# A change to a kernel

A Trainium2 kernel in raw Bass. Each change is traced through the code before it is run; then its result is given, and at the end why.

## The kernel

This version passes the check below. Parts that the changes do not touch are left out, as marked.

~~~python
from contextlib import ExitStack
import concourse.bass as bass
from concourse import mybir
F32 = mybir.dt.float32
F32R = mybir.dt.float32r
BF16 = mybir.dt.bfloat16
I32 = mybir.dt.int32
ALU = mybir.AluOpType
ACT = mybir.ActivationFunctionType
AX_X = mybir.AxisListType.X
P = 128
OPEN_TOKENS = (40, 91, 123)
CLOSE_TOKENS = (41, 93, 125)
EMB_SCALE = 0.15
EPS = 1e-5
ABSENT = -1e30
def level_tower(nc, x, emb, Wq, bq, Wk, bk, Wv, bv, Wo, bo, W1, b1, W2, b2, out):
    B, S = x.shape
    L, D = emb.shape
    KVD = Wk.shape[1]
    HD = 16
    KV = KVD // HD
    G = D // HD // KV
    F = W1.shape[0]
    KC = D // P
    FC = F // P
    BG = P // L
    NG = B // BG
    HALF = NG // 2
    H2 = G // 2
    GB = BG * KV
    RH = HALF * P
    VW = KVD + KV
# ... lines 34 to 36 left out
    with ctx:
        def sb(name, shape, dt=F32):
            return ctx.enter_context(nc.sbuf_tensor(name, shape, dt))
        def sem(name):
            return ctx.enter_context(nc.semaphore(name))
        pswt = [ctx.enter_context(nc.psum_tensor(f"pswt{i}", [P, 512], F32)) for i in range(2)]
        psmisc = [ctx.enter_context(nc.psum_tensor(f"psmisc{i}", [P, 512], F32)) for i in range(2)]
        psg = [ctx.enter_context(nc.psum_tensor(f"psg{i}", [P, 512], F32)) for i in range(NG)]
# ... lines 45 to 55 stand in the diff
        bo_bc = sb("bo_bc", [P, D])
        b2_bc = sb("b2_bc", [P, D])
        b1c = sb("b1c", [P, FC])
        w1 = sb("w1", [P, FC, D])
# ... lines 60 to 66 stand in the diff
        bm = sb("bm", [P, BG])
        km = sb("km", [P, KV])
        pidx = sb("pidx", [P, 1], I32)
        pint = sb("pint", [P, 3], I32)
# ... lines 71 to 80 stand in the diff
        oh = sb("oh", [P, NG, S], F32R)
        cnt = sb("cnt", [P, NG])
        neg = sb("neg", [P, NG], BF16)
# ... lines 84 to 92 stand in the diff
        rs1 = sb("rs1", [P, 1])
        xn1 = sb("xn1", [P, D])
        xT1 = sb("xT1", [P, KC, P])
        qs = sb("qs", [P, P], F32R)
        ktm = sb("ktm", [P, P])
# ... lines 98 to 103 stand in the diff
        ms = sb("ms", [64, NG, P], F32R)
        et = sb("et", [P, NG, BG, P])
        rec = sb("rec", [P, NG, GB])
# ... lines 107 to 112 left out
        ve2 = sb("ve2", [P, NG])
        rs2 = sb("rs2", [P, NG])
        xn2 = sb("xn2", [P, NG, D])
# ... lines 116 to 125 stand in the diff
        hr = sb("hr", [P, NHB, RH])
        hh = sb("hh", [P, NHB, RH], F32R)
# ... lines 128 to 132 left out
        d_tok, d_emb, d_wq, d_wk, d_wv, d_bq, d_bk, d_bv = (sem("d_" + n) for n in "tok emb wq wk wv bq bk bv".split())
        d_bo, d_b1, d_b2 = (sem("d_" + n) for n in "bo b1 b2".split())
        d_w1 = [sem(f"d_w1_{i}") for i in range(2)]
        d_w2 = [sem(f"d_w2_{i}") for i in range(2)]
        d_wo = [sem(f"d_wo_{i}") for i in range(4)]
        d_out = sem("d_out")
        c_ones = sem("c_ones")
        c_iota = sem("c_iota")
        c_misc = sem("c_misc")
        c_pnum = sem("c_pnum")
        c_ident = sem("c_ident")
        c_sel = sem("c_sel")
        c_bm = sem("c_bm")
# ... lines 146 to 152 stand in the diff
        v_cnt = sem("v_cnt")
        v_neg = sem("v_neg")
# ... lines 155 to 163 stand in the diff
        g_rs1 = sem("g_rs1")
        v_xn1 = sem("v_xn1")
        p_xT1 = sem("p_xT1")
        a_xT1 = sem("a_xT1")
        p_k = sem("p_k")
        p_q = sem("p_q")
        p_v = sem("p_v")
        v_ktm = sem("v_ktm")
        v_khi = sem("v_khi")
        v_klo = sem("v_klo")
# ... lines 174 to 182 stand in the diff
        p_mt = sem("p_mt")
        a_ms = sem("a_ms")
# ... lines 185 to 187 left out
        a_exp = sem("a_exp")
# ... lines 189 to 199 left out
        g_rs2 = sem("g_rs2")
        v_xn2 = sem("v_xn2")
# ... lines 202 to 209 stand in the diff
        p_wt = sem("p_wt")
        a_wt = sem("a_wt")
        p_f1 = sem("p_f1")
        a_hr = sem("a_hr")
# ... lines 214 to 224 left out
        w1_rows = W1.rearrange("(p j) d -> p j d", j=FC)
        w2_rows = W2.rearrange("(c p) f -> p c f", p=P)
        wo_rows = Wo.rearrange("(k a e d) n -> a e k d n", k=KV, a=2, e=H2)
# ... lines 228 to 238 stand in the diff
            for i in range(2):
                sp.dma_start(w2[:, i, :], w2_rows[:, i, :]).then_inc(d_w2[i], 16)
# ... lines 241 to 251 left out
        def _(pool):
            nc.gpsimd.memset(sc0[:], 0.0).then_inc(c_scan, 1)
            nc.gpsimd.memset(sc1[:], 0.0).then_inc(c_scan, 1)
            pool.wait_ge(c_scan, 2)
# ... lines 256 to 279 stand in the diff
                nc.gpsimd.tensor_tensor(rs2[:, g:g + 1], ve2[:, g:g + 1], mhalf[:], ALU.pow).then_inc(g_rs2, 1)
# ... lines 281 to 307 stand in the diff
                j = 2 * (u % 4)
                if u < 4:
                    nc.scalar.activation(w1T[:, j:j + 2, :, :].rearrange("p j k f -> p (j k f)"), src, ACT.Copy).then_inc(a_wt, 1)
                else:
                    nc.scalar.activation(w2T[:, j:j + 2, :].rearrange("p j d -> p (j d)"), src, ACT.Copy).then_inc(a_wt, 1)
            def max_out(g):
                act.wait_ge(p_mt, g + 1)
# ... lines 315 to 325 stand in the diff
                for a in range(2):
                    dst = cT[64 * a:64 * a + 64, g].rearrange("p e b l -> p b e l")
                    nc.scalar.activation(dst, src[:, a], ACT.Copy).then_inc(a_cT, 1)
            def x_hi(g):
                act.wait_ge(p_xT2, g + 1)
                nc.scalar.activation(xhi[:, :, g, :], psg[g][:, 0:KC * P].rearrange("p (k n) -> p k n", k=KC),
                                     ACT.Copy).then_inc(a_xhi, 1)
            def hidden(h, j):
                n = h * FC + j
                act.wait_ge(p_f1, n + 1)
                if n == 0:
                    act.wait_ge(d_b1, 16)
                if n >= NHB:
                    act.wait_ge(v_hl, n - NHB + 1)
                nc.scalar.activation(hr[:, n % NHB, :], pswt[n % 2][:, 0:RH], ACT.Relu, bias=b1c[:, j:j + 1]).then_inc(a_hr, 1)
            def result(g):
                for b in range(2):
# ... lines 343 to 380 stand in the diff
            hidden(1, 4)
            hidden(1, 5)
            result(1)
            hidden(1, 6)
            hidden(1, 7)
            result(2)
            result(3)
# ... lines 388 to 484 stand in the diff
                    dve.wait_ge(c_misc, 2)
                V.tensor_reduce(mx[:, g, :], psg[g][:, :].rearrange("p (n l) -> p n l", l=L), AX_X, ALU.max).then_inc(v_mx, 1)
                dve.wait_ge(v_mx, g + 1)
                V.tensor_copy(mxr[:, g, 0:GB], mx[:, g, :]).then_inc(v_mhi, 1)
                dve.wait_ge(v_mhi, g + 1)
                V.tensor_tensor(mxr[:, g, 32:32 + GB], mx[:, g, :], mxr[:, g, 0:GB].bitcast(F32), ALU.subtract).then_inc(v_mlo, 1)
            def normalise(g):
                dve.wait_ge(p_ctx, g + 1)
                src = psg[g][:, 0:BG * VW].rearrange("p (b v) -> p b v", b=BG)
                V.reciprocal(rec[:, g, :].rearrange("p (b k) -> p b k", b=BG), src[:, :, KVD:VW]).then_inc(v_rec, 1)
                dve.wait_ge(v_rec, g + 1)
                V.tensor_tensor(cn[:, g, :].rearrange("p (b k d) -> p b k d", b=BG, k=KV),
# ... lines 497 to 506 stand in the diff
                dve.wait_ge(v_st2, g + 1)
                V.bn_aggr(mv2[:, g, :], st2[:, g, :]).then_inc(v_mv2, 1)
                dve.wait_ge(v_mv2, g + 1)
                V.tensor_scalar(ve2[:, g:g + 1], mv2[:, g, 1:2], EPS, None, ALU.add).then_inc(v_ve2, 1)
            def norm_rows(g):
                dve.wait_ge(g_rs2, g + 1)
                V.tensor_scalar(xn2[:, g, :], hq[:, g, :], mv2[:, g, 0:1], rs2[:, g:g + 1], ALU.subtract, ALU.mult).then_inc(v_xn2, 1)
# ... lines 514 to 517 left out
            def hidden_split(h, j):
                n = h * FC + j
                dve.wait_ge(a_hr, n + 1)
                if n >= NHB:
                    dve.wait_ge(p_f2, n - NHB + 1)
                V.tensor_copy(hh[:, n % NHB, :], hr[:, n % NHB, :]).then_inc(v_hh, 1)
                dve.wait_ge(v_hh, n + 1)
                V.tensor_tensor(hl[:, n % NHB, :], hr[:, n % NHB, :], hh[:, n % NHB, :].bitcast(F32), ALU.subtract).then_inc(v_hl, 1)
            def final_rows(g):
# ... lines 527 to 535 left out
                V.tensor_tensor(flo[:, g, :], fin[:, g, :], fhi[:, g, :].bitcast(F32), ALU.subtract).then_inc(v_flo, 1)
            def result(g):
                for b in range(2, BG):
                    dve.wait_ge(p_out, g * BG + b + 1)
                    ins = V.tensor_copy(osb[:, g, b, :], psg[b][:, 0:D])
# ... lines 541 to 585 stand in the diff
            for j in range(1, 4):
                hidden_split(1, j)
            result(0)
            hidden_split(1, 4)
            hidden_split(1, 5)
            result(1)
# ... lines 592 to 605 stand in the diff
            pe.wait_ge(v_lev, 1)
# ... lines 607 to 647 stand in the diff
                   identb[:].rearrange("p (b l) -> p b l", b=BG).unsqueeze(2).to_broadcast([P, BG, KV, L]),
                   start=False, stop=True).then_inc(p_s, 1)
            def max_t(g):
# ... lines 651 to 659 stand in the diff
                rhs = qs[:].unsqueeze(1).to_broadcast([P, BG, P])
                mm(psg[g][:, :], khi[:], rhs, start=True, stop=False)
                mm(psg[g][:, :], klo[:], rhs, start=False, stop=True)
                pe.wait_ge(a_ms, g + 1)
                pe.wait_ge(c_sel, 2)
                for b in range(BG):
                    ins = mm(psg[g][:, b * P:(b + 1) * P], sel4[:, b * P:(b + 1) * P], ms[:, g, :], start=False, stop=True,
# ... lines 667 to 676 stand in the diff
                for b in range(BG):
                    ins = nc.tensor.transpose(psg[g][0:64, b * P:(b + 1) * P], cn[:, g, b * KVD:(b + 1) * KVD], identf[:])
                ins.then_inc(p_cT, 1)
            def out_proj(g):
                pe.wait_ge(a_cT, 2 * (g + 1))
                if g == 0:
                    for i in range(4):
                        pe.wait_ge(d_wo[i], 16)
                for e in range(H2):
                    ins = mm(psg[g][:, 0:D], cT[:, g, e].rearrange("p b l -> p (b l)"), wo[:, e, :], start=(e == 0), stop=(e == H2 - 1))
                ins.then_inc(p_wo, 1)
            def rows_t(g):
                pe.wait_ge(v_xn2, g + 1)
                for k in range(KC):
# ... lines 691 to 729 stand in the diff
                        ins = mm(pswt[n % 2][:, 0:RH], w1T[:, j, k, :], part[:, k, HALF * h:HALF * (h + 1), :].rearrange("p g n -> p (g n)"),
                                 start=(m == 0 and k == 0), stop=(m == 1 and k == KC - 1))
                ins.then_inc(p_f1, 1)
            def ffn2(h, j):
                n = h * FC + j
                pe.wait_ge(v_hl, n + 1)
# ... lines 736 to 742 stand in the diff
                    for m, part in enumerate((hh, hl)):
                        ins = mm(psmisc[r][:, 0:D], part[:, n % NHB, r * P:(r + 1) * P], w2T[:, j, :],
                                 start=(j == 0 and m == 0), stop=(j == FC - 1 and m == 1))
# ... lines 746 to 748 left out
            def spread(g):
                pe.wait_ge(v_flo, g + 1)
                if g == 0:
                    pe.wait_ge(v_xlo, NG)
                for b in range(BG):
                    if g > 0:
                        pe.wait_ge((a_out, v_out)[b // 2], g)
# ... lines 756 to 823 stand in the diff
_INS = ["x", "L0_tok_level_emb", "L0_attn_Wq", "L0_attn_bq", "L0_attn_Wk", "L0_attn_bk", "L0_attn_Wv", "L0_attn_bv",
# ... lines 825 to 841 left out
~~~

## The check

Each version is built for the chip and then run in the instruction-level simulator with its race detector on. The run must end, and the outputs must be finite and agree with the reference within bounds. A version can fail by a data race, a semaphore race, a deadlock, NaN or inf, wrong values, a read of memory that it has not written, or a refusal by the build. The simulator fills memory that was never written with NaN and refuses most reads of bytes that still belong to an earlier tile.

## Change 1, to the kernel above

~~~diff
--- before.py
+++ after.py
@@ -45,11 +45,11 @@
         tok = sb("tok", [B, S], I32)
         emb4 = sb("emb4", [P, D])
         wq = sb("wq", [P, KC, D])
-        wqh = sb("wqh", [P, KC, G, 2, KVD])
+        wqh = sb("wqh", [P, KC, G, KVD])
         wk = sb("wk", [P, KC, 2, KVD])
         wv = sb("wv", [P, KC, KVD])
         brow = sb("brow", [1, D])
-        bqr = sb("bqr", [1, G, 2, KVD])
+        bqr = sb("bqr", [1, G, KVD])
         bkr = sb("bkr", [1, 2, KVD])
         bvr = sb("bvr", [1, KVD])
         wo = sb("wo", [P, H2, D])
@@ -60,7 +60,6 @@
         w2 = sb("w2", [P, KC, F])
         identf = sb("identf", [P, P])
         identb = sb("identb", [P, P], BF16)
-        nidentb = sb("nidentb", [P, P], BF16)
         ones = sb("ones", [P, P])
         sel4 = sb("sel4", [64, 512], F32R)
         selb = sb("selb", [B, 512], BF16)
@@ -71,10 +70,12 @@
         pnum = sb("pnum", [P, 3])
         ridx = sb("ridx", [P, P], I32)
         rmod = sb("rmod", [P, P], I32)
-        jdx = sb("jdx", [P, 512], I32)
+        jdx = sb("jdx", [P, GB], I32)
+        warm = sb("warm", [P, 512], BF16)
+        tiny = sb("tiny", [1, 2])
         rep = sb("rep", [P, P], BF16)
         mhalf = sb("mhalf", [P, 1])
-        cmp = sb("cmp", [B, 5, S])
+        cmp = sb("cmp", [B, 7, S])
         sc0 = sb("sc0", [B, 2 * S])
         sc1 = sb("sc1", [B, 2 * S])
         lev = sb("lev", [B, 2 * S], BF16)
@@ -84,9 +85,6 @@
         cb = sb("cb", [P, NG, BG], BF16)
         cpos = sb("cpos", [P, B])
         cabs = sb("cabs", [P, B])
-        lnc0 = sb("lnc0", [P, B])
-        lnc = sb("lnc", [P, B])
-        h0 = sb("h0", [P, D])
         st1 = sb("st1", [P, 6])
         mv1 = sb("mv1", [P, 2])
         ve1 = sb("ve1", [P, 1])
@@ -98,6 +96,7 @@
         khi = sb("khi", [P, P], F32R)
         klo = sb("klo", [P, P], F32R)
         vo = sb("vo", [P, VW])
+        voc = sb("voc", [P, B, VW])
         eb = sb("eb", [P, D])
         mx = sb("mx", [P, NG, GB])
         mxr = sb("mxr", [P, NG, 64], F32R)
@@ -116,10 +115,10 @@
         xhi = sb("xhi", [P, KC, NG, P], F32R)
         xlo = sb("xlo", [P, KC, NG, P], F32R)
         asum = sb("asum", [P, 4])
-        ascr = sb("ascr", [P, 1024])
-        thr = sb("thr", [P, 4])
-        tpos = sb("tpos", [P, 2, 2048], BF16)
-        tneg = sb("tneg", [P, 2, 2048], BF16)
+        thr = sb("thr", [P, 2])
+        aw = sb("aw", [P, 2, 2048])
+        sg = sb("sg", [P, 2, 2048], BF16)
+        tern = sb("tern", [P, 2, 2048], BF16)
         w1T = sb("w1T", [P, FC, KC, P], F32R)
         w2T = sb("w2T", [P, FC, D], F32R)
         NHB = 3
@@ -146,7 +145,11 @@
         c_mod = sem("c_mod")
         c_rep = sem("c_rep")
         c_scan = sem("c_scan")
-        v_delta = sem("v_delta")
+        v_warm = sem("v_warm")
+        a_table = sem("a_table")
+        v_cmp = sem("v_cmp")
+        v_pair = sem("v_pair")
+        v_sum = sem("v_sum")
         v_lev = sem("v_lev")
         p_lev = sem("p_lev")
         v_oh = sem("v_oh")
@@ -155,9 +158,6 @@
         v_cb = sem("v_cb")
         p_cnt = sem("p_cnt")
         v_cpos = sem("v_cpos")
-        a_ln = sem("a_ln")
-        v_lnc = sem("v_lnc")
-        v_h0 = sem("v_h0")
         v_st1 = sem("v_st1")
         v_mv1 = sem("v_mv1")
         v_ve1 = sem("v_ve1")
@@ -174,9 +174,9 @@
         v_qhi = sem("v_qhi")
         v_qs = sem("v_qs")
         v_vo = sem("v_vo")
-        g_eb = sem("g_eb")
-        g_bqr = sem("g_bqr")
-        g_wqh = sem("g_wqh")
+        v_eb = sem("v_eb")
+        g_voc = sem("g_voc")
+        a_bqr = sem("a_bqr")
         a_wqh = sem("a_wqh")
         p_s = sem("p_s")
         v_mx = sem("v_mx")
@@ -202,8 +202,8 @@
         p_xT2 = sem("p_xT2")
         a_xhi = sem("a_xhi")
         v_xlo = sem("v_xlo")
-        v_abs = sem("v_abs")
         a_abs = sem("a_abs")
+        a_sgn = sem("a_sgn")
         p_gam = [sem(f"p_gam{i}") for i in range(2)]
         v_thr = sem("v_thr")
         v_tern = sem("v_tern")
@@ -228,11 +228,7 @@
         @block.sync
         def _(sp):
             sp.dma_start(tok[:], x).then_inc(d_tok, 16)
-            sp.dma_start(emb4[:], emb.unsqueeze(0).to_broadcast([BG, L, D])).then_inc(d_emb, 16)
-            for r in range(2):
-                sp.dma_start(wk[:, :, r, :], Wk.rearrange("(c p) n -> p c n", p=P)).then_inc(d_wk, 16)
             sp.dma_start(wq[:], Wq.rearrange("(c p) n -> p c n", p=P)).then_inc(d_wq, 16)
-            sp.dma_start(wv[:], Wv.rearrange("(c p) n -> p c n", p=P)).then_inc(d_wv, 16)
             for i in range(2):
                 c = slice(i * FC // 2, (i + 1) * FC // 2)
                 sp.dma_start(w1[:, c, :], w1_rows[:, c, :]).then_inc(d_w1[i], 16)
@@ -256,24 +252,25 @@
             nc.gpsimd.memset(sc1[:].rearrange("b (s e) -> b s e", e=2)[:, :, 0:1], float(1 - L)).then_inc(c_scan, 1)
             nc.gpsimd.iota(pidx[:], pattern=[[0, 1]], base=0, channel_multiplier=1).then_inc(c_iota, 1)
             nc.gpsimd.iota(ridx[:], pattern=[[-1, P]], base=P, channel_multiplier=1).then_inc(c_iota, 1)
-            nc.gpsimd.iota(jdx[:], pattern=[[1, GB], [0, L]], base=0, channel_multiplier=0).then_inc(c_iota, 1)
+            nc.gpsimd.iota(jdx[:], pattern=[[1, GB]], base=0, channel_multiplier=0).then_inc(c_iota, 1)
+            nc.gpsimd.memset(mhalf[:], -0.5).then_inc(c_misc, 1)
             nc.gpsimd.memset(ones[:], 1.0).then_inc(c_ones, 1)
-            nc.gpsimd.memset(mhalf[:], -0.5).then_inc(c_misc, 1)
+            for a in range(2):
+                for e in range(H2):
+                    pool.dma_start(wo[64 * a:64 * a + 64, e, :], wo_rows[a, e]).then_inc(d_wo[2 * a + e], 16)
             nc.gpsimd.memset(mxr[:].bitcast(F32), 0.0).then_inc(c_misc, 1)
-            pool.wait_ge(d_bq, 16)
-            for r in range(2):
-                nc.gpsimd.tensor_copy(bqr[0:1, :, r, :].rearrange("p h (k d) -> p h k d", k=KV),
-                                      brow[:].rearrange("p (k h d) -> p h k d", k=KV, h=G)).then_inc(g_bqr, 1)
-            pool.wait_ge(d_wq, 16)
-            for r in range(2):
-                nc.gpsimd.tensor_copy(wqh[:, 0, :, r, :].rearrange("p h (k d) -> p h k d", k=KV),
-                    wq[:, 0, :].rearrange("p (k h d) -> p h k d", k=KV, h=G)).then_inc(g_wqh, 1)
             pool.wait_ge(v_ve1, 1)
             pool.wait_ge(c_misc, 2)
             nc.gpsimd.tensor_tensor(rs1[:], ve1[:], mhalf[:], ALU.pow).then_inc(g_rs1, 1)
-            pool.wait_ge(v_h0, 1)
-            pool.wait_ge(d_bo, 16)
-            nc.gpsimd.tensor_tensor(eb[:], h0[:], bo_bc[:], ALU.add).then_inc(g_eb, 1)
+            pool.dma_start(bo_bc[:], bo.unsqueeze(0).to_broadcast([P, D])).then_inc(d_bo, 16)
+            pool.dma_start(b1c[:], b1.rearrange("(p j) -> p j", j=FC)).then_inc(d_b1, 16)
+            pool.dma_start(b2_bc[:], b2.unsqueeze(0).to_broadcast([P, D])).then_inc(d_b2, 16)
+            pool.wait_ge(v_vo, 2)
+            pool.wait_ge(v_cpos, 2)
+            for g in range(NG):
+                bs = slice(g * BG, (g + 1) * BG)
+                nc.gpsimd.tensor_tensor(voc[:, bs, :], vo[:].unsqueeze(1).to_broadcast([P, BG, VW]),
+                                        cpos[:, bs].unsqueeze(2).to_broadcast([P, BG, VW]), ALU.mult).then_inc(g_voc, 1)
             pool.wait_ge(d_b2, 16)
             for g in range(NG):
                 pool.wait_ge(v_ve2, g + 1)
@@ -281,27 +278,32 @@
                 nc.gpsimd.tensor_tensor(hb[:, g, :], hq[:, g, :], b2_bc[:], ALU.add).then_inc(g_hb, 1)
         @block.scalar
         def _(act):
+            act.dma_start(emb4[:], emb.unsqueeze(0).to_broadcast([BG, L, D])).then_inc(d_emb, 16)
+            for r in range(2):
+                act.dma_start(wk[:, :, r, :], Wk.rearrange("(c p) n -> p c n", p=P)).then_inc(d_wk, 16)
+            act.dma_start(brow[:], bq.unsqueeze(0)).then_inc(d_bq, 16)
             act.dma_start(bkr[:], bk.unsqueeze(0).unsqueeze(0).to_broadcast([1, 2, KVD])).then_inc(d_bk, 16)
-            act.dma_start(brow[:], bq.unsqueeze(0)).then_inc(d_bq, 16)
+            act.dma_start(wv[:], Wv.rearrange("(c p) n -> p c n", p=P)).then_inc(d_wv, 16)
             act.dma_start(bvr[:], bv.unsqueeze(0)).then_inc(d_bv, 16)
-            act.dma_start(bo_bc[:], bo.unsqueeze(0).to_broadcast([P, D])).then_inc(d_bo, 16)
-            for a in range(2):
-                for e in range(H2):
-                    act.dma_start(wo[64 * a:64 * a + 64, e, :], wo_rows[a, e]).then_inc(d_wo[2 * a + e], 16)
-            act.dma_start(b1c[:], b1.rearrange("(p j) -> p j", j=FC)).then_inc(d_b1, 16)
-            act.dma_start(b2_bc[:], b2.unsqueeze(0).to_broadcast([P, D])).then_inc(d_b2, 16)
+            act.wait_ge(v_warm, 2)
+            nc.scalar.activation(tiny[0:1, 1:2], tiny[0:1, 0:1], ACT.Exp).then_inc(a_table, 1)
+            act.wait_ge(d_bq, 16)
+            nc.scalar.activation(bqr[:].rearrange("p h (k d) -> p h k d", k=KV), brow[:].rearrange("p (k h d) -> p h k d", k=KV, h=G),
+                                 ACT.Copy).then_inc(a_bqr, 1)
             act.wait_ge(d_wq, 16)
-            for r in range(2):
-                nc.scalar.activation(wqh[:, 1, :, r, :].rearrange("p h (k d) -> p h k d", k=KV),
-                    wq[:, 1, :].rearrange("p (k h d) -> p h k d", k=KV, h=G), ACT.Copy).then_inc(a_wqh, 1)
+            for k in range(KC):
+                nc.scalar.activation(wqh[:, k].rearrange("p h (k d) -> p h k d", k=KV),
+                                     wq[:, k, :].rearrange("p (k h d) -> p h k d", k=KV, h=G), ACT.Copy).then_inc(a_wqh, 1)
             act.wait_ge(p_xT1, 1)
             nc.scalar.activation(xT1[:], psmisc[0][:, 0:KC * P].rearrange("p (k n) -> p k n", k=KC), ACT.Copy).then_inc(a_xT1, 1)
-            def abs_sum(w, i):
-                src = w1[:, FC // 2:, :].rearrange("p j d -> p (j d)") if w == 0 else w2[:, 1, :]
-                act.wait_ge((d_w1, d_w2)[w][1], 16)
-                if w:
-                    act.wait_ge(a_abs, 1)
-                nc.scalar.activation(ascr[:], src, ACT.Abs, accum_out=asum[:, 2 * w + 1:2 * w + 2]).then_inc(a_abs, 1)
+            def halves(w, i):
+                return w1[:, i * FC // 2:(i + 1) * FC // 2, :].rearrange("p j d -> p (j d)") if w == 0 else w2[:, i, :]
+            def magnitudes(w, i):
+                act.wait_ge((d_w1, d_w2)[w][i], 16)
+                nc.scalar.activation(aw[:, w, i * 1024:(i + 1) * 1024], halves(w, i), ACT.Abs,
+                                     accum_out=asum[:, 2 * w + i:2 * w + i + 1]).then_inc(a_abs, 1)
+            def signs(w, i):
+                nc.scalar.activation(sg[:, w, i * 1024:(i + 1) * 1024], halves(w, i), ACT.Sign).then_inc(a_sgn, 1)
             def weights_out(u):
                 act.wait_ge(p_wt, u + 1)
                 src = pswt[u % 2][:, :]
@@ -315,11 +317,12 @@
                 nc.scalar.activation(ms[:, g, :], psmisc[g % 2][0:64, 0:P], ACT.Copy).then_inc(a_ms, 1)
             def exps(g):
                 act.wait_ge(p_et, g + 1)
-                act.wait_ge(v_lnc, 1)
+                if g == 0:
+                    act.wait_ge(v_cpos, 2)
                 for b in range(BG):
                     n = g * BG + b
                     nc.scalar.activation(et[:, g, b, :], psg[g][:, b * P:(b + 1) * P], ACT.Exp,
-                                         bias=lnc[:, n:n + 1]).then_inc(a_exp, 1)
+                                         bias=cabs[:, n:n + 1]).then_inc(a_exp, 1)
             def ctx_out(g):
                 act.wait_ge(p_cT, g + 1)
                 src = psg[g][0:64, :].rearrange("p (b a e l) -> p a b e l", b=BG, a=2, e=H2)
@@ -343,38 +346,40 @@
                     act.wait_ge(p_out, g * BG + b + 1)
                     ins = nc.scalar.activation(osb[:, g, b, :], psg[b][:, 0:D], ACT.Copy)
                 ins.then_inc(a_out, 1)
-            act.wait_ge(v_cpos, 1)
-            nc.scalar.activation(lnc0[:], cpos[:], ACT.Ln).then_inc(a_ln, 1)
-            abs_sum(0, 0)
-            abs_sum(1, 0)
+            for i in range(2):
+                magnitudes(0, i)
+            for i in range(2):
+                signs(0, i)
             max_out(0)
+            magnitudes(1, 0)
             max_out(1)
             exps(0)
+            max_out(2)
             exps(1)
-            for u in range(4):
-                weights_out(u)
+            max_out(3)
+            magnitudes(1, 1)
+            exps(2)
             ctx_out(0)
+            exps(3)
             ctx_out(1)
+            weights_out(0)
+            weights_out(1)
+            ctx_out(2)
             x_hi(0)
+            weights_out(2)
+            weights_out(3)
+            ctx_out(3)
             x_hi(1)
+            signs(1, 0)
+            signs(1, 1)
+            x_hi(2)
+            x_hi(3)
+            hidden(0, 0)
+            hidden(0, 1)
             for u in range(4, 8):
                 weights_out(u)
-            hidden(0, 0)
-            max_out(2)
-            max_out(3)
-            hidden(0, 1)
-            exps(2)
-            hidden(0, 2)
-            exps(3)
-            hidden(0, 3)
-            hidden(0, 4)
-            ctx_out(2)
-            ctx_out(3)
-            hidden(0, 5)
-            hidden(0, 6)
-            x_hi(2)
-            x_hi(3)
-            hidden(0, 7)
+            for j in range(2, FC):
+                hidden(0, j)
             for j in range(4):
                 hidden(1, j)
             result(0)
@@ -388,97 +393,88 @@
         @block.vector
         def _(dve):
             V = nc.vector
+            V.memset(warm[:], 0.0).then_inc(v_warm, 1)
+            V.memset(tiny[:], 0.0).then_inc(v_warm, 1)
             dve.wait_ge(c_iota, 1)
             V.tensor_scalar(pint[:, 0:1], pidx[:], L - 1, None, ALU.bitwise_and).then_inc(c_mod, 1)
             V.tensor_scalar(pint[:, 1:2], pidx[:], 4, KV - 1, ALU.logical_shift_right, ALU.bitwise_and).then_inc(c_mod, 1)
             V.tensor_scalar(pint[:, 2:3], pidx[:], 5, None, ALU.logical_shift_right).then_inc(c_mod, 1)
             dve.wait_ge(c_iota, 2)
             V.tensor_scalar(identf[:], ridx[:], float(P), None, ALU.is_equal).then_inc(c_ident, 1)
-            V.tensor_scalar(identb[:], ridx[:], float(P), None, ALU.is_equal).then_inc(c_ident, 1)
-            V.tensor_scalar(nidentb[:], ridx[:], float(P), -1.0, ALU.is_equal, ALU.mult).then_inc(c_ident, 1)
-            V.tensor_scalar(rmod[:], ridx[:], L - 1, None, ALU.bitwise_and).then_inc(c_mod, 1)
-            dve.wait_ge(c_mod, 4)
+            dve.wait_ge(c_mod, 3)
             V.tensor_copy(pnum[:], pint[:]).then_inc(c_pnum, 1)
-            V.tensor_scalar(rep[:], rmod[:], 0.0, None, ALU.is_equal).then_inc(c_rep, 1)
-            dve.wait_ge(c_pnum, 1)
-            dve.wait_ge(c_iota, 3)
-            heads = jdx[:].rearrange("p (n l) -> p n l", l=L)[:, 0:KV, 0]
-            V.tensor_scalar(selb[:], jdx[0:B, :], pnum[0:B, 0:1], None, ALU.is_equal).then_inc(c_sel, 1)
-            V.tensor_scalar(sel4[:], jdx[0:64, :], pnum[0:64, 0:1], -1.0, ALU.is_equal, ALU.mult).then_inc(c_sel, 1)
-            V.tensor_scalar(km[:], heads, pnum[:, 1:2], None, ALU.is_equal).then_inc(c_bm, 1)
-            V.tensor_scalar(bm[:], heads, pnum[:, 2:3], None, ALU.is_equal).then_inc(c_bm, 1)
-            steps = [0]
-            def link(ins):
-                steps[0] += 1
-                ins.then_inc(v_delta, 1)
-                dve.wait_ge(v_delta, steps[0])
             dve.wait_ge(d_tok, 16)
-            link(V.tensor_scalar(cmp[:, 0, :], tok[:], float(OPEN_TOKENS[0]), None, ALU.is_equal))
-            link(V.scalar_tensor_tensor(cmp[:, 1, :], tok[:], float(OPEN_TOKENS[1]), cmp[:, 0, :], ALU.is_equal, ALU.add))
-            link(V.scalar_tensor_tensor(cmp[:, 2, :], tok[:], float(OPEN_TOKENS[2]), cmp[:, 1, :], ALU.is_equal, ALU.add))
-            link(V.scalar_tensor_tensor(cmp[:, 3, :], tok[:], float(CLOSE_TOKENS[0]), cmp[:, 2, :], ALU.is_equal, ALU.subtract))
-            link(V.scalar_tensor_tensor(cmp[:, 4, :], tok[:], float(CLOSE_TOKENS[1]), cmp[:, 3, :], ALU.is_equal, ALU.add))
+            for i, t in enumerate(OPEN_TOKENS):
+                V.tensor_scalar(cmp[:, i, :], tok[:], float(t), None, ALU.is_equal).then_inc(v_cmp, 1)
+            for i, t in enumerate(CLOSE_TOKENS):
+                dve.wait_ge(v_cmp, i + 1)
+                V.scalar_tensor_tensor(cmp[:, 3 + i, :], tok[:], float(t), cmp[:, i, :], ALU.is_equal, ALU.subtract).then_inc(v_pair, 1)
+            dve.wait_ge(v_pair, 2)
+            V.tensor_tensor(cmp[:, 6, :], cmp[:, 3, :], cmp[:, 4, :], ALU.add).then_inc(v_sum, 1)
+            dve.wait_ge(d_emb, 16)
+            V.bn_stats(st1[:], emb4[:]).then_inc(v_st1, 1)
+            dve.wait_ge(v_pair, 3)
+            dve.wait_ge(v_sum, 1)
             dve.wait_ge(c_scan, 3)
-            link(V.scalar_tensor_tensor(sc0[:].rearrange("b (s e) -> b s e", e=2)[:, :, 0], tok[:], float(CLOSE_TOKENS[2]),
-                                        cmp[:, 4, :], ALU.is_equal, ALU.add))
-            V.tensor_tensor_scan(lev[:], sc0[:], sc1[:], 0.0, ALU.subtract, ALU.max).then_inc(v_lev, 1)
-            dve.wait_ge(d_emb, 16)
-            V.tensor_scalar(h0[:], emb4[:], EMB_SCALE, None, ALU.mult).then_inc(v_h0, 1)
-            dve.wait_ge(v_h0, 1)
-            V.bn_stats(st1[:], h0[:]).then_inc(v_st1, 1)
+            V.tensor_tensor(sc0[:].rearrange("b (s e) -> b s e", e=2)[:, :, 0], cmp[:, 6, :], cmp[:, 5, :], ALU.add).then_inc(v_sum, 1)
             dve.wait_ge(v_st1, 1)
             V.bn_aggr(mv1[:], st1[:]).then_inc(v_mv1, 1)
             dve.wait_ge(v_mv1, 1)
-            V.tensor_scalar(ve1[:], mv1[:, 1:2], EPS, None, ALU.add).then_inc(v_ve1, 1)
+            V.tensor_scalar(ve1[:], mv1[:, 1:2], EPS / EMB_SCALE ** 2, None, ALU.add).then_inc(v_ve1, 1)
+            dve.wait_ge(v_sum, 2)
+            V.tensor_tensor_scan(lev[:], sc0[:], sc1[:], 0.0, ALU.subtract, ALU.max).then_inc(v_lev, 1)
+            dve.wait_ge(c_pnum, 1)
+            dve.wait_ge(c_iota, 3)
+            V.tensor_scalar(selb[:].rearrange("p (n l) -> p n l", l=L), jdx[0:B, :].unsqueeze(2).to_broadcast([B, GB, L]),
+                            pnum[0:B, 0:1], None, ALU.is_equal).then_inc(c_sel, 1)
             dve.wait_ge(g_rs1, 1)
-            V.tensor_scalar(xn1[:], h0[:], mv1[:, 0:1], rs1[:, 0:1], ALU.subtract, ALU.mult).then_inc(v_xn1, 1)
-            dve.wait_ge(p_lev, 1)
-            V.tensor_scalar(oh[:].rearrange("p g s -> p (g s)"), psmisc[1][:, :], pnum[:, 0:1], None, ALU.is_equal).then_inc(v_oh, 1)
-            dve.wait_ge(v_oh, 1)
-            V.tensor_reduce(cnt[:], oh[:].bitcast(F32), AX_X, ALU.add).then_inc(v_cnt, 1)
-            dve.wait_ge(v_cnt, 1)
-            V.tensor_scalar(neg[:], cnt[:], 0.5, ABSENT, ALU.is_lt, ALU.mult).then_inc(v_neg, 1)
+            V.tensor_scalar(xn1[:], emb4[:], mv1[:, 0:1], rs1[:, 0:1], ALU.subtract, ALU.mult).then_inc(v_xn1, 1)
+            V.tensor_scalar(km[:], jdx[:, 0:KV], pnum[:, 1:2], None, ALU.is_equal).then_inc(c_bm, 1)
+            V.tensor_scalar(bm[:], jdx[:, 0:KV], pnum[:, 2:3], None, ALU.is_equal).then_inc(c_bm, 1)
+            V.tensor_scalar(identb[:], ridx[:], float(P), None, ALU.is_equal).then_inc(c_ident, 1)
+            V.tensor_scalar(rmod[:], ridx[:], L - 1, None, ALU.bitwise_and).then_inc(c_mod, 1)
+            dve.wait_ge(c_mod, 4)
+            V.tensor_scalar(rep[:], rmod[:], 0.0, None, ALU.is_equal).then_inc(c_rep, 1)
+            V.tensor_scalar(sel4[:].rearrange("p (n l) -> p n l", l=L), jdx[0:64, :].unsqueeze(2).to_broadcast([64, GB, L]),
+                            pnum[0:64, 0:1], -1.0, ALU.is_equal, ALU.mult).then_inc(c_sel, 1)
             dve.wait_ge(c_bm, 2)
-            V.tensor_tensor(cb[:], cnt[:].unsqueeze(2).to_broadcast([P, NG, BG]),
-                            bm[:].unsqueeze(1).to_broadcast([P, NG, BG]), ALU.mult).then_inc(v_cb, 1)
             dve.wait_ge(p_k, 1)
             V.scalar_tensor_tensor(ktm[:].rearrange("p (k l) -> p k l", k=KV),
                                    psmisc[1][:, 0:L].unsqueeze(1).to_broadcast([P, KV, L]), SCALE,
                                    km[:].unsqueeze(2).to_broadcast([P, KV, L]), ALU.mult, ALU.mult).then_inc(v_ktm, 1)
             dve.wait_ge(v_ktm, 1)
             V.tensor_copy(khi[:], ktm[:]).then_inc(v_khi, 1)
+            dve.wait_ge(p_lev, 1)
+            V.tensor_scalar(oh[:].rearrange("p g s -> p (g s)"), pswt[0][:, :], pnum[:, 0:1], None, ALU.is_equal).then_inc(v_oh, 1)
             dve.wait_ge(v_khi, 1)
             V.tensor_tensor(klo[:], ktm[:], khi[:].bitcast(F32), ALU.subtract).then_inc(v_klo, 1)
             dve.wait_ge(p_q, 1)
-            V.tensor_copy(qs[:], psmisc[1][:, P:2 * P]).then_inc(v_qhi, 1)
+            V.tensor_copy(qs[0:64, :], psg[3][0:64, 0:P]).then_inc(v_qhi, 1)
+            dve.wait_ge(v_oh, 1)
+            V.tensor_reduce(cnt[:], oh[:].bitcast(F32), AX_X, ALU.add).then_inc(v_cnt, 1)
             dve.wait_ge(v_qhi, 1)
-            V.tensor_tensor(qs[64:P, :], psmisc[1][64:P, P:2 * P], qs[64:P, :].bitcast(F32), ALU.subtract).then_inc(v_qs, 1)
+            V.tensor_tensor(qs[64:P, :], psg[3][0:64, 0:P], qs[0:64, :].bitcast(F32), ALU.subtract).then_inc(v_qs, 1)
+            dve.wait_ge(v_cnt, 1)
+            V.tensor_scalar(neg[:], cnt[:], 0.5, ABSENT, ALU.is_lt, ALU.mult).then_inc(v_neg, 1)
+            V.tensor_tensor(cb[:], cnt[:].unsqueeze(2).to_broadcast([P, NG, BG]),
+                            bm[:].unsqueeze(1).to_broadcast([P, NG, BG]), ALU.mult).then_inc(v_cb, 1)
             dve.wait_ge(p_v, 1)
             V.tensor_tensor(vo[:, 0:KVD].rearrange("p (k d) -> p k d", k=KV),
-                            psmisc[1][:, 2 * P:2 * P + KVD].rearrange("p (k d) -> p k d", k=KV),
+                            psg[2][:, 0:KVD].rearrange("p (k d) -> p k d", k=KV),
                             bm[:].unsqueeze(2).to_broadcast([P, KV, HD]), ALU.mult).then_inc(v_vo, 1)
             V.tensor_copy(vo[:, KVD:VW], bm[:]).then_inc(v_vo, 1)
             dve.wait_ge(p_cnt, 1)
-            V.tensor_scalar(cpos[:], psmisc[0][:, 0:B], 1.0, None, ALU.max).then_inc(v_cpos, 1)
-            V.tensor_scalar(cabs[:], psmisc[0][:, 0:B], 0.5, ABSENT, ALU.is_lt, ALU.mult).then_inc(v_cpos, 1)
-            def abs_sum(w):
-                src = w1[:, 0:FC // 2, :].rearrange("p j d -> p (j d)") if w == 0 else w2[:, 0, :]
-                dve.wait_ge((d_w1, d_w2)[w][0], 16)
-                V.tensor_reduce(asum[:, 2 * w:2 * w + 1], src, AX_X, ALU.add, apply_absolute_value=True).then_inc(v_abs, 1)
-            def thresholds(w):
+            V.tensor_copy(cpos[:], pswt[1][:, 0:B]).then_inc(v_cpos, 1)
+            V.tensor_scalar(cabs[:], pswt[1][:, 0:B], 0.5, ABSENT, ALU.is_lt, ALU.mult).then_inc(v_cpos, 1)
+            def threshold(w):
                 dve.wait_ge(p_gam[w], 1)
-                for i, s in enumerate((1.0, -1.0)):
-                    V.tensor_scalar(thr[:, 2 * w + i:2 * w + i + 1], psmisc[w][:, 500:501], s * 0.5 / (D * F), s * 0.5 * EPS,
-                                    ALU.mult, ALU.add).then_inc(v_thr, 1)
+                V.tensor_scalar(thr[:, w:w + 1], (pswt[1], psmisc[1])[w][:, 500:501], 0.5 / (D * F), 0.5 * EPS,
+                                ALU.mult, ALU.add).then_inc(v_thr, 1)
             def ternary(w, q):
-                if q == 0:
-                    dve.wait_ge(v_thr, 2 * w + 2)
-                flat = w1[:].rearrange("p j d -> p (j d)") if w == 0 else w2[:].rearrange("p c f -> p (c f)")
-                if q == 0:
-                    dve.wait_ge((d_w1, d_w2)[w][1], 16)
+                dve.wait_ge(v_thr, w + 1)
+                dve.wait_ge(a_sgn, 2 * w + q // 2 + 1)
                 c = slice(512 * q, 512 * q + 512)
-                V.tensor_scalar(tpos[:, w, c], flat[:, c], thr[:, 2 * w:2 * w + 1], None, ALU.is_gt).then_inc(v_tern, 1)
-                V.tensor_scalar(tneg[:, w, c], flat[:, c], thr[:, 2 * w + 1:2 * w + 2], None, ALU.is_lt).then_inc(v_tern, 1)
+                V.scalar_tensor_tensor(tern[:, w, c], aw[:, w, c], thr[:, w:w + 1], sg[:, w, c], ALU.is_gt, ALU.mult).then_inc(v_tern, 1)
             def maxima(g):
                 dve.wait_ge(p_s, g + 1)
                 if g == 0:
@@ -497,10 +493,13 @@
                                 src[:, :, 0:KVD].rearrange("p b (k d) -> p b k d", k=KV),
                                 rec[:, g, :].rearrange("p (b k) -> p b k", b=BG).unsqueeze(3).to_broadcast([P, BG, KV, HD]),
                                 ALU.mult).then_inc(v_cn, 1)
+            def table_bias():
+                dve.wait_ge(d_bo, 16)
+                V.scalar_tensor_tensor(eb[:], emb4[:], EMB_SCALE, bo_bc[:], ALU.mult, ALU.add).then_inc(v_eb, 1)
             def residual_stats(g):
                 dve.wait_ge(p_wo, g + 1)
                 if g == 0:
-                    dve.wait_ge(g_eb, 1)
+                    dve.wait_ge(v_eb, 1)
                 V.tensor_tensor(hq[:, g, :], psg[g][:, 0:D], eb[:], ALU.add).then_inc(v_hq, 1)
                 dve.wait_ge(v_hq, g + 1)
                 V.bn_stats(st2[:, g, :], hq[:, g, :]).then_inc(v_st2, 1)
@@ -541,45 +540,37 @@
                 ins.then_inc(v_out, 1)
             maxima(0)
             maxima(1)
-            dve.wait_ge(a_ln, 1)
-            dve.wait_ge(v_cpos, 2)
-            V.tensor_tensor(lnc[:], lnc0[:], cabs[:], ALU.add).then_inc(v_lnc, 1)
-            abs_sum(0)
-            thresholds(0)
-            for q in range(2):
-                ternary(0, q)
-            normalise(0)
-            normalise(1)
-            for q in range(2, 4):
-                ternary(0, q)
-            residual_stats(0)
-            residual_stats(1)
-            norm_rows(0)
-            norm_rows(1)
             maxima(2)
             maxima(3)
-            abs_sum(1)
+            threshold(0)
+            table_bias()
+            ternary(0, 0)
+            normalise(0)
+            ternary(0, 1)
+            normalise(1)
+            ternary(0, 2)
+            normalise(2)
+            residual_stats(0)
+            ternary(0, 3)
+            norm_rows(0)
+            residual_stats(1)
+            normalise(3)
+            norm_rows(1)
+            threshold(1)
+            residual_stats(2)
             x_lo(0)
             x_lo(1)
-            thresholds(1)
-            for q in range(4):
-                ternary(1, q)
-            hidden_split(0, 0)
-            hidden_split(0, 1)
-            hidden_split(0, 2)
-            normalise(2)
-            hidden_split(0, 3)
-            normalise(3)
-            hidden_split(0, 4)
-            residual_stats(2)
+            norm_rows(2)
             residual_stats(3)
-            hidden_split(0, 5)
-            norm_rows(2)
             norm_rows(3)
-            hidden_split(0, 6)
+            ternary(1, 0)
+            ternary(1, 1)
             x_lo(2)
             x_lo(3)
-            hidden_split(0, 7)
+            ternary(1, 2)
+            ternary(1, 3)
+            for j in range(FC):
+                hidden_split(0, j)
             hidden_split(1, 0)
             final_rows(0)
             final_rows(1)
@@ -592,14 +583,28 @@
             hidden_split(1, 6)
             hidden_split(1, 7)
             final_rows(2)
+            result(2)
             final_rows(3)
-            result(2)
             result(3)
         @block.tensor
         def _(pe):
             mm = nc.tensor.matmul
+            def warm_up(n):
+                for _ in range(n):
+                    mm(psg[0][:, :], warm[:, 0:P], warm[:], start=True, stop=True)
+            pe.wait_ge(v_warm, 1)
+            warm_up(11)
+            pe.wait_ge(c_ones, 1)
+            pe.wait_ge(d_bk, 16)
+            mm(psmisc[1][:, 0:L], bkr[:].rearrange("p r n -> p (r n)"), ones[0:1, 0:L], start=True, stop=False)
+            pe.wait_ge(a_bqr, 1)
+            for h in range(G):
+                mm(psg[3][0:64, h * L:(h + 1) * L], bqr[:, h], ones[0:1, 0:L], start=(h == 0), stop=False, skip_group_check=True)
+            pe.wait_ge(d_bv, 16)
+            mm(psg[2][:, 0:KVD], ones[0:1, :], bvr[:], start=True, stop=False)
+            warm_up(2)
             pe.wait_ge(v_xn1, 1)
-            pe.wait_ge(c_ident, 3)
+            pe.wait_ge(c_ident, 1)
             for k in range(KC):
                 ins = nc.tensor.transpose(psmisc[0][:, k * P:(k + 1) * P], xn1[:, k * P:(k + 1) * P], identf[:])
             ins.then_inc(p_xT1, 1)
@@ -607,41 +612,34 @@
             pe.wait_ge(c_sel, 1)
             levels = lev[:].rearrange("b (s e) -> b s e", e=2)[:, :, 1]
             for g in range(NG):
-                ins = mm(psmisc[1][:, g * S:(g + 1) * S], selb[:, g * P:(g + 1) * P], levels, start=True, stop=True)
+                ins = mm(pswt[0][:, g * S:(g + 1) * S], selb[:, g * P:(g + 1) * P], levels, start=True, stop=True)
             ins.then_inc(p_lev, 1)
-            pe.wait_ge(v_oh, 1)
             pe.wait_ge(a_xT1, 1)
-            pe.wait_ge(c_ones, 1)
             pe.wait_ge(d_wk, 32)
-            pe.wait_ge(d_bk, 16)
             for k in range(KC):
-                mm(psmisc[1][:, 0:L], wk[:, k].rearrange("p r n -> p (r n)"), xT1[:, k, 0:L], start=(k == 0), stop=False)
-            mm(psmisc[1][:, 0:L], bkr[:].rearrange("p r n -> p (r n)"), ones[0:1, 0:L], start=False, stop=True).then_inc(p_k, 1)
-            pe.wait_ge(g_wqh, 2)
-            pe.wait_ge(a_wqh, 2)
-            pe.wait_ge(g_bqr, 2)
-            pe.wait_ge(v_ktm, 1)
+                ins = mm(psmisc[1][:, 0:L], wk[:, k].rearrange("p r n -> p (r n)"), xT1[:, k, 0:L], start=False, stop=(k == KC - 1))
+            ins.then_inc(p_k, 1)
+            pe.wait_ge(a_wqh, KC)
             for h in range(G):
-                dst = psmisc[1][:, P + h * L:P + (h + 1) * L]
                 for k in range(KC):
-                    mm(dst, wqh[:, k, h].rearrange("p r n -> p (r n)"), xT1[:, k, 0:L], start=(k == 0), stop=False)
-                ins = mm(dst, bqr[:, h].rearrange("p r n -> p (r n)"), ones[0:1, 0:L], start=False, stop=True)
+                    ins = mm(psg[3][0:64, h * L:(h + 1) * L], wqh[:, k, h], xT1[:, k, 0:L], start=False, stop=(k == KC - 1),
+                             skip_group_check=True)
             ins.then_inc(p_q, 1)
             pe.wait_ge(d_wv, 16)
-            pe.wait_ge(d_bv, 16)
-            pe.wait_ge(v_qs, 1)
-            dst = psmisc[1][:, 2 * P:2 * P + KVD]
             for k in range(KC):
-                mm(dst, xT1[:, k, :], wv[:, k, :], start=(k == 0), stop=False)
-            mm(dst, ones[0:1, :], bvr[:], start=False, stop=True).then_inc(p_v, 1)
+                ins = mm(psg[2][:, 0:KVD], xT1[:, k, :], wv[:, k, :], start=False, stop=(k == KC - 1))
+            ins.then_inc(p_v, 1)
             pe.wait_ge(v_cb, 1)
             pe.wait_ge(c_rep, 1)
-            mm(psmisc[0][:, 0:B], rep[:], cb[:].rearrange("p g b -> p (g b)"), start=True, stop=True).then_inc(p_cnt, 1)
+            mm(pswt[1][:, 0:B], rep[:], cb[:].rearrange("p g b -> p (g b)"), start=True, stop=True).then_inc(p_cnt, 1)
             def scores(g):
                 if g == 0:
                     pe.wait_ge(v_qs, 1)
                     pe.wait_ge(v_klo, 1)
                     pe.wait_ge(v_neg, 1)
+                    pe.wait_ge(c_ident, 2)
+                if g == 2:
+                    pe.wait_ge(v_vo, 1)
                 mm(psg[g][:, :], qs[:], khi[:].unsqueeze(1).to_broadcast([P, BG, P]), start=True, stop=False)
                 mm(psg[g][:, :], qs[:], klo[:].unsqueeze(1).to_broadcast([P, BG, P]), start=False, stop=False)
                 mm(psg[g][:, :], neg[:, g:g + 1].to_broadcast([P, P]),
@@ -651,9 +649,6 @@
                 pe.wait_ge(v_mlo, g + 1)
                 if g >= 2:
                     pe.wait_ge(a_ms, g - 1)
-                else:
-                    pe.wait_ge(v_cpos, 2)
-                    pe.wait_ge(v_vo, 1)
                 nc.tensor.transpose(psmisc[g % 2][0:64, 0:P], mxr[:, g, :].bitcast(F32),
                                     identf[:]).then_inc(p_mt, 1)
             def exponents(g):
@@ -667,10 +662,10 @@
                              skip_group_check=True)
                 ins.then_inc(p_et, 1)
             def context(g):
-                pe.wait_ge(v_vo, 2)
+                pe.wait_ge(g_voc, g + 1)
                 pe.wait_ge(a_exp, BG * (g + 1))
                 for b in range(BG):
-                    ins = mm(psg[g][:, b * VW:(b + 1) * VW], et[:, g, b, :], vo[:], start=True, stop=True)
+                    ins = mm(psg[g][:, b * VW:(b + 1) * VW], et[:, g, b, :], voc[:, g * BG + b, :], start=True, stop=True)
                 ins.then_inc(p_ctx, 1)
             def context_t(g):
                 pe.wait_ge(v_cn, g + 1)
@@ -691,39 +686,39 @@
                     ins = nc.tensor.transpose(psg[g][:, k * P:(k + 1) * P], xn2[:, g, k * P:(k + 1) * P], identf[:])
                 ins.then_inc(p_xT2, 1)
             def abs_total(w):
-                pe.wait_ge(v_abs, w + 1)
-                pe.wait_ge(a_abs, w + 1)
+                pe.wait_ge(a_abs, 2 * (w + 1))
                 if w == 0:
-                    pe.wait_ge(a_ms, 1)
+                    pe.wait_ge(v_cpos, 2)
+                else:
+                    pe.wait_ge(a_ms, 4)
                 for i in range(2):
-                    ins = mm(psmisc[w][:, 500:501], ones[:], asum[:, 2 * w + i:2 * w + i + 1], start=(i == 0), stop=(i == 1))
+                    ins = mm((pswt[1], psmisc[1])[w][:, 500:501], ones[:], asum[:, 2 * w + i:2 * w + i + 1], start=(i == 0), stop=(i == 1))
                 ins.then_inc(p_gam[w], 1)
             def weights_t(u):
                 w, i = divmod(u, 4)
-                if w == 0:
-                    pe.wait_ge(v_tern, 2 * (i + 1))
-                else:
-                    pe.wait_ge(v_tern, 16)
-                if u >= 2:
+                pe.wait_ge(v_tern, i + 1 if w == 0 else 8)
+                if u in (4, 5):
+                    pe.wait_ge(a_hr, u - 3)
+                elif u >= 2:
                     pe.wait_ge(a_wt, u - 1)
                 for jj in range(2):
                     for k in range(KC):
                         j = 2 * i + jj
-                        dst = pswt[u % 2][:, (jj * KC + k) * P:(jj * KC + k + 1) * P]
-                        for n, (t, idn) in enumerate(((tpos, identb), (tneg, nidentb))):
-                            if w == 0:
-                                src = t[:, 0, j * D + k * P:j * D + (k + 1) * P]
-                            else:
-                                src = t[:, 1, k * F:(k + 1) * F].rearrange("p (f j) -> p j f", j=FC)[:, j]
-                            ins = mm(dst, src, idn[:], start=(n == 0), stop=(n == 1))
+                        if w == 0:
+                            src = tern[:, 0, j * D + k * P:j * D + (k + 1) * P]
+                        else:
+                            src = tern[:, 1, k * F:(k + 1) * F].rearrange("p (f j) -> p j f", j=FC)[:, j]
+                        ins = mm(pswt[u % 2][:, (jj * KC + k) * P:(jj * KC + k + 1) * P], src, identb[:], start=True, stop=True)
                 ins.then_inc(p_wt, 1)
             def ffn1(h, j):
                 n = h * FC + j
-                if n == 0:
-                    pe.wait_ge(a_wt, 8)
+                if n < 2:
+                    pe.wait_ge(a_wt, 4)
+                elif n < 4:
+                    pe.wait_ge(a_wt, 5 + n)
                 if j == 0:
                     pe.wait_ge(v_xlo, HALF * (h + 1))
-                if n >= 2:
+                if n >= 4:
                     pe.wait_ge(a_hr, n - 1)
                 for m, part in enumerate((xhi, xlo)):
                     for k in range(KC):
@@ -736,7 +731,8 @@
                 if j == 0:
                     if h == 0:
                         pe.wait_ge(a_ms, 4)
-                        pe.wait_ge(v_thr, 4)
+                        pe.wait_ge(v_thr, 2)
+                        pe.wait_ge(a_wt, 8)
                     else:
                         pe.wait_ge(v_fin, 2)
                 for r in range(HALF):
@@ -756,68 +752,65 @@
                     q = slice(L * b, L * (b + 1))
                     mm(psg[b][:, 0:D], oh[q, g, :], fhi[q, g, :], start=True, stop=False)
                     mm(psg[b][:, 0:D], oh[q, g, :], flo[q, g, :], start=False, stop=True).then_inc(p_out, 1)
-            for g in range(NG):
-                scores(g)
+            scores(0)
+            scores(1)
+            scores(2)
             max_t(0)
+            scores(3)
             max_t(1)
             exponents(0)
+            max_t(2)
             exponents(1)
+            max_t(3)
+            exponents(2)
             context(0)
+            exponents(3)
+            abs_total(0)
             context(1)
-            abs_total(0)
-            for u in range(2):
-                weights_t(u)
             context_t(0)
+            context(2)
             context_t(1)
-            for u in range(2, 4):
-                weights_t(u)
             out_proj(0)
+            weights_t(0)
+            weights_t(1)
+            context_t(2)
+            context(3)
             out_proj(1)
+            weights_t(2)
+            rows_t(0)
+            context_t(3)
+            weights_t(3)
+            out_proj(2)
             abs_total(1)
-            rows_t(0)
             rows_t(1)
+            out_proj(3)
+            rows_t(2)
+            rows_t(3)
+            ffn1(0, 0)
+            ffn1(0, 1)
             for u in range(4, 8):
                 weights_t(u)
-            ffn1(0, 0)
-            max_t(2)
-            max_t(3)
-            ffn1(0, 1)
-            exponents(2)
-            exponents(3)
-            ffn2(0, 0)
             ffn1(0, 2)
-            context(2)
-            ffn2(0, 1)
-            ffn1(0, 3)
-            context(3)
-            ffn2(0, 2)
-            ffn1(0, 4)
-            context_t(2)
-            context_t(3)
-            ffn2(0, 3)
-            ffn1(0, 5)
-            out_proj(2)
-            out_proj(3)
-            ffn2(0, 4)
-            ffn1(0, 6)
-            ffn2(0, 5)
-            rows_t(2)
-            rows_t(3)
-            ffn1(0, 7)
-            ffn2(0, 6)
+            for j in range(3, FC):
+                ffn2(0, j - 3)
+                ffn1(0, j)
+            ffn2(0, FC - 3)
+            ffn2(0, FC - 2)
             ffn1(1, 0)
-            ffn2(0, 7)
-            for j in range(1, 4):
+            ffn2(0, FC - 1)
+            ffn1(1, 1)
+            for j in range(2, 4):
                 ffn1(1, j)
-                ffn2(1, j - 1)
+                ffn2(1, j - 2)
             spread(0)
             for j in range(4, 6):
                 ffn1(1, j)
-                ffn2(1, j - 1)
+                ffn2(1, j - 2)
             spread(1)
             for j in range(6, FC):
                 ffn1(1, j)
-                ffn2(1, j - 1)
+                ffn2(1, j - 2)
+            ffn2(1, FC - 2)
             ffn2(1, FC - 1)
             spread(2)
             spread(3)
~~~

### Trace

1. Hunks in diff order.
   - Buffers: `wqh` and `bqr` lose their duplicate axis. `nidentb`, `lnc0`, `lnc`, `h0`, `ascr`, `tpos` and `tneg` go. `warm`, `tiny`, `voc`, `aw`, `sg` and `tern` come. `jdx` shrinks, `cmp` grows to 7 rows and `thr` drops to 2 columns.
   - Semaphores: `v_warm`, `a_table`, `v_cmp`, `v_pair`, `v_sum`, `v_eb`, `g_voc`, `a_bqr` and `a_sgn` replace the delta, ln, h0, `g_*` and `v_abs` ones.
   - DMA: `emb4`, `wk` and `wv` move to the scalar queue; `wo`, `bo_bc`, `b1c` and `b2_bc` move to the Pool queue.
   - Pool: the copies go and `voc = vo * cpos` comes.
   - Scalar: bias and wq permutes, magnitudes, signs, new order.
   - Vector: new level chain, statistics on raw `emb4`, single ternary, new order.
   - Tensor: warm-up matmuls, biases first, q in psg[3], v in psg[2], levels in pswt[0], counts and gamma 0 in pswt[1], new order.

2. Shapes. D=256, L=32, KVD=64, KV=4, G=4, BG=4, B=16, NG=4, S=128, F=1024, KC=2, FC=8, GB=16. Largest SBUF growth: `aw` 16384 bytes for `ascr` 4096, `voc` 4352, `warm` 1024, `cmp` 1024. Savings are near 6 KiB, so growth is near 12 KiB. The printed buffers, with likely sizes for the hidden ones, reach about 180 KiB, clear of the limit.

3. Level chain. Each `cmp[i]` is an opening test. `cmp[3+i]` = close − `cmp[i]`, after `v_cmp` i+1. `cmp[6]` adds rows 3 and 4 after `v_pair` 2. The write into `sc0` waits `v_pair` 3, `v_sum` 1 and `c_scan` 3; the scan waits `v_sum` 2. The sum is closes minus opens, as before.

4. Statistics. (0.15e − 0.15m)/sqrt(0.0225v + EPS) equals (e − m)/sqrt(v + EPS/0.0225), which is the new `ve1` constant. `eb` is now 0.15·emb4 + bo after `d_bo`. The algebra agrees.

5. `jdx[:, 0:KV]` holds 0..3. `selb` column n·32+l compares n with the partition number and equals the old table; `sel4` likewise. `c_mod` reaches 3 before `pnum` and 4 before `rep`. `c_ident` totals 2, and the waits ask for 1 and 2.

6. Do biases first break accumulation? psg[3] takes h=0 with `start=True`, then h=1..3 with start False on disjoint 32-column pieces. By the Trainium skill on PSUM, the first matmul clears the bank's bits for the quadrants written (0 and 1), later pieces overwrite and set bits, and the weight matmuls then add. Warm-up writes psg[0] and the transposes write psmisc[0], so neither clears bits in psg[3], psg[2] or psmisc[1]. The sums survive.

7. q split. `qs[0:64]` is copied from psg[3][0:64]; then `qs[64:P]` = psg[3][0:64] − `qs[0:64]` after `v_qhi`. One PSUM input and one SBUF input, both at partition 0, output at 64. `ctx_out` already shifts 64 partitions on another engine. `scores(0)` waits `v_qs`, which covers reuse of psg[3]; `scores(2)` waits `v_vo` 1, the op that read psg[2].

8. Counts. `exps` now uses bias `cabs` only, and `context` uses `voc[:, g*BG+b, :]`. exp(s)·count·v and exp(s)·count for the denominator columns equal the former ln form. For count 0, `cabs` is −1e30, exp gives 0 and `cpos` is 0, with no ln and no inf. Pool waits `v_vo` 2 and `v_cpos` 2; the tensor engine waits `g_voc` g+1.

9. Ternary. `a_abs` runs 1, 2 for w1 and 3, 4 for w2; `abs_total` waits 2 then 4. `ternary(w,q)` waits `v_thr` w+1 and `a_sgn` 2w+q//2+1: q=0,1 need half 0 and q=2,3 half 1. `aw` is covered through gamma. |w|>thr times sign equals pos minus neg.

10. pswt rotation. pswt[0] levels are read by `oh`, before any `v_tern`. pswt[1]: counts read (`v_cpos` 2), then gamma at column 500, read by `threshold(0)`; `weights_t(1)` waits `v_tern` 2, behind it. `weights_t` u=2,3 wait `a_wt` 1,2; `ffn1` n=0,1 wait `a_wt` 4; u=4,5 wait `a_hr` 1,2; u=6,7 wait `a_wt` 5,6; n=2,3 wait `a_wt` 7,8; n=4 waits `a_hr` 3, the drain of n=2. Every reuse has its drain.

11. psmisc. `max_t(1)` follows `v_klo`, hence the `ktm` read. Could gamma 1 at psmisc[1] meet `max_out(3)`? `abs_total(1)` waits `a_ms` 4. `ffn2(0,0)` waits `v_thr` 2, `a_ms` 4 and `a_wt` 8. Ordered.

12. Can the new orders deadlock in attention? ACT `max_out(2)` needs `max_t(2)`, which follows `exponents(0)` (`a_ms` 1). `ctx_out(0)` needs `context_t(0)`, which needs `normalise(0)`, behind `threshold(0)`, whose `abs_total(0)` follows `exponents(3)` (`a_ms` 4, already issued). `context(2)` needs `a_exp` 12, given before `ctx_out(0)`. `context(3)` needs `exps(3)`, after `ctx_out(0)`, which is free by then. `x_hi(0)` needs `rows_t(0)`, which needs `norm_rows(0)` and `weights_t(2)` (`v_tern` 3, `a_wt` 1): present. `out_proj(3)` needs `ctx_out(3)`, after `weights_out(3)` (`v_tern` 4). `rows_t(2)` needs `norm_rows(2)`, after `x_lo(1)`, which needs `x_hi(1)` and `rows_t(1)`, issued earlier. No cycle.

13. FFN. `hidden_split` n=3 waits `p_f2` 1, from `ffn2(0,0)`, issued before `ffn1(0,3)`. `ffn2(1,0)` waits `v_fin` 2; vector reaches `final_rows` after split 8, needing `p_f2` 6 and then `ffn2(0,7)`, issued before. Split 11 needs `p_f2` 9 = `ffn2(1,0)`. `spread(1)` needs both result(0) parts, which follow split 11 and hidden 11; both precede it. At the tail, `result(2)` needs `spread(2)`, which needs `v_flo` 3 from `final_rows(2)`; `spread(3)` needs `final_rows(3)`. It drains.

14. New first reads. `warm` comes behind `v_warm` 1, `tiny` behind 2, `bqr` behind `a_bqr`, `ones` behind `c_ones`, all `wqh` behind `a_wqh` 2. `mhalf` and `mxr` both count in `c_misc` on Pool, and readers wait 2. `d_wk` has two DMAs and waits for the full 32.

15. Forecast: no fault was found. The riskiest new access is the psg[3] accumulation opened by biases and then read into both halves of `qs`; `pe.wait_ge(v_qs, 1)` closes its reuse and the single h=0 start keeps the sums. Remaining doubt lies in builder acceptance and in left-out lines.

Verdict before the run: it passes the check (chance of passing: 83 in 100).

### Result

The version passed the check.

## Why change 1 passed

A near version failed with a data race:

~~~text
PsumBankConflict: PSUM bank conflict (core 0): PE WRITE(pswt0) and the earlier Activation READ(pswt0) both use PSUM bank 0, partitions 0-31, and nothing orders them: the earlier instruction is Activation instruction #57 and engine PE is only synchronized with Activation instructions through #56.
Prior Instruction I-205 : ACT Activation wait:S[d_b1]>=16 out=[dt.float32@hr_set:[[768, 128], [1, 256]]] in=[dt.float32@pswt0_set:[[512, 128], [1, 256]], dt.float32@b1c_set:[[8, 128], [1, 1]], 1, 0] func=ActivationFunctionType.Relu  update:S[a_hr]++1
[cut]
~~~

From that version to this one:

~~~diff
--- before.py
+++ after.py
@@ -698,5 +698,7 @@
                 w, i = divmod(u, 4)
                 pe.wait_ge(v_tern, i + 1 if w == 0 else 8)
-                if u >= 2:
+                if u in (4, 5):
+                    pe.wait_ge(a_hr, u - 3)
+                elif u >= 2:
                     pe.wait_ge(a_wt, u - 1)
                 for jj in range(2):
@@ -713,9 +715,9 @@
                 if n < 2:
                     pe.wait_ge(a_wt, 4)
-                elif n == 2:
-                    pe.wait_ge(a_wt, 8)
+                elif n < 4:
+                    pe.wait_ge(a_wt, 5 + n)
                 if j == 0:
                     pe.wait_ge(v_xlo, HALF * (h + 1))
-                if n >= 2:
+                if n >= 4:
                     pe.wait_ge(a_hr, n - 1)
                 for m, part in enumerate((xhi, xlo)):
~~~

The tensor engine issues `ffn1(0, 0)` and `ffn1(0, 1)` before `weights_t(4)` to `weights_t(7)`, so the two uses share `pswt`. `ffn1(0, 0)` fills `pswt[0]` and `hidden(0, 0)` reads it, incrementing `a_hr`; `weights_t(4)` then overwrites that bank.

Besides `v_tern` 8, the near version waited only `pe.wait_ge(a_wt, u - 1)`, thus `a_wt` 3 at u=4. That proves `weights_out(2)` done; `v_tern` 8 reaches, through `x_lo(3)`, no further than `x_hi(3)`. Neither says anything about the later `hidden(0, 0)`. Its message names the Activation read I-205, whose `wait:S[d_b1]>=16`, Relu and `a_hr` update mark it as `hidden(0, 0)`. The message as printed does not name the PE writer, but by the code it is `weights_t(4)`, the next writer of that bank; the later `weights_t(6)` waits `a_wt` 5, which the scalar engine gives only after `hidden(0, 0)`.

Here `pe.wait_ge(a_hr, u - 3)` asks for `a_hr` 1 at u=4 and 2 at u=5. Next, u=6 and u=7 wait `a_wt` 5 and 6. `pe.wait_ge(a_wt, 5 + n)` then gives 7 and 8 for n=2 and n=3, and n=4 resumes with `a_hr` 3. Each write follows the previous reader of its own bank.

The rule comes from the message: a write by one engine and an earlier read by another engine in one bank and the same partitions need an order. The PSUM page of the Trainium skill agrees, calling such overlap by two engines a hardware error. The near version was not run on a chip.

The trace in hindsight. The forecast was right. Step 10 decided it: it recounts the chain as `a_wt` 4 for n=0,1, `a_hr` 1,2 for u=4,5, `a_wt` 5,6 for u=6,7, `a_wt` 7,8 for n=2,3 and `a_hr` 3 for n=4, all matching the code. Step 15 ranked the psg[3] accumulation as riskiest, while the near version broke in the `pswt` rotation that step 10 closed. Step 2's total "about 180 KiB" rested partly on guessed sizes, and step 13 leaned on left-out lines of `final_rows` and the `p_f2` increment. The pass settles builder acceptance and the left-out lines for the simulator; it settles nothing about a chip.

To carry over. When a reorder interleaves two uses of one rotating PSUM bank pair, list every writer of each bank in issue order, and check that each has a wait that covers the reader that last used that bank, switching semaphores where the old one no longer covers it.
